# A change to a kernel

A Trainium2 kernel in raw Bass for eight cores. Each change is traced through the code before it is run; then its result is given, and at the end why.

## The inputs

From the reference program:

~~~python
kernel_name = 'mk_hybrid_d1_jaxref_1024_9a2c65'
~~~

The reference program's inputs, by name, type and shape, before any split over the cores:

~~~text
L0_attn_a_x: float32 [16, 2048, 1024]
L0_attn_a_w_q: float32 [1024, 1024]
L0_attn_a_w_k: float32 [1024, 1024]
L0_attn_a_w_v: float32 [1024, 1024]
L0_attn_a_w_o: float32 [1024, 1024]
L0_attn_b_Wqkv: float32 [1024, 3072]
L0_attn_b_bqkv: float32 [3072]
L0_attn_b_Wproj: float32 [1024, 1024]
L0_attn_b_bproj: float32 [1024]
L0_attn_b_gamma: float32 []
L0_ffn_G1_R: float32 [1, 32, 4, 32]
L0_ffn_G2_R: float32 [4, 16, 1, 16]
L0_ffn_G1_I: float32 [1, 32, 4, 32]
L0_ffn_G2_I: float32 [4, 16, 1, 16]
L0_ffn_bias_real: float32 [512]
L0_ffn_bias_imag: float32 [512]
~~~

## The kernel

This version passes the check below. Parts that the changes do not touch are left out, as marked.

~~~python
import contextlib
from math import factorial
import numpy as np
import concourse.bass as bass
import concourse.mybir as mybir
from concourse.bass_utils import run_bass_kernel_spmd
F32 = mybir.dt.float32
BF16 = mybir.dt.bfloat16
AF = mybir.ActivationFunctionType
ALU = mybir.AluOpType
AP = bass.AP
NCORE = 8
SEQ = 2
S = 2048
E = 1024
NT = 16
NPRE = 6
EPS = 1e-5
TWOPI_HI = np.float32(2 * np.pi)
D_HI = np.float32(np.float64(2 * np.pi) - np.float64(TWOPI_HI))
# ... lines 21 to 29 stand in the diff
ARENA = 210944
O_XT = 0
O_YQ = 32768
O_R3 = 65536
O_QK = O_R3
O_V = O_R3 + 32768
O_P = O_R3 + 57344
# ... lines 37 to 44 left out
O_W = O_R4
# ... lines 46 to 49 left out
O_TAB = 167936
O_XR = 184320
O_XH = 196608
O_TMP = 200704
O_R = 208896
XSLOT1 = [O_XR, O_XR + 4096, O_XR + 8192] + [O_QK + 16384 + i * 4096 for i in range(4)]
XSLOT = [O_XR, O_XR + 4096, O_XR + 8192, O_R3 + 65536]
XSLOTB = [O_XR, O_XR + 4096, O_XR + 8192, O_R3 + 57344, O_R3 + 61440]
class Tally:
    def __init__(self):
        self.n = {}
    def up(self, name, by=1):
        self.n[name] = self.n.get(name, 0) + by
# ... lines 63 to 70 stand in the diff
        "os0", "os1", "os2", "os3", "os4", "dec", "dece", "ur", "tm", "te", "sb", "mk", "mk1", "eb", "avm", "dr", "x3",
        "fPE", "fDVE", "fACT")
def build_nc():
    nc = bass.Bass("TRN2", target_bir_lowering=False)
    def din(name, shape, dt=F32):
        return nc.dram_tensor(name, shape, dt, kind="ExternalInput").ap()
    x_in = din("x", [SEQ, S, E])
    wqkv_a = din("wqkv_a", [4, 128, 6144])
# ... lines 79 to 81 left out
    wv_b = din("wv_b", [128, 8192])
    wp_b = din("wp_b", [128, 8192])
    bcol_in = din("bcol", [128, 24])
    bproj = din("bproj", [1, E])
    gam = din("gam", [1, 1])
    aexp = din("aexp", [2, 4, 512, 512])
    bexp = din("bexp", [2, 4, 512, 512])
    bffn = din("bffn", [1, E])
    out_t = nc.dram_tensor("out", [SEQ, S, E], F32, kind="ExternalOutput").ap()
    xscr = nc.dram_tensor("xscr", [SEQ, S, E], F32, kind="Internal").ap()
# ... lines 92 to 97 stand in the diff
            return es.enter_context(nc.sbuf_tensor(name, shape, dt))
        sem = {k: es.enter_context(nc.semaphore("s_" + k)) for k in SEMS}
        ar = sb("arena", [128, ARENA // 2], BF16)
        cpool = sb("cpool", [128, 8])
        identb = sb("identb", [128, 128], BF16)
        bcol = sb("bcol_s", [128, 24])
        bcolb = sb("bcolb", [128, 24], BF16)
        onesb = sb("onesb", [128, 1], BF16)
        qbias = sb("qbias", [128, 8])
        ucol = sb("ucol", [128, 8], BF16)
        c0col = sb("c0col", [128, 1])
        lngc = sb("lngc", [128, 1])
# ... lines 110 to 123 stand in the diff
            return ar[p0:p1, off // 2:off // 2 + n]
        def fv(off, n, p0=0, p1=128):
            return ar[p0:p1, off // 2:off // 2 + 2 * n].bitcast(F32)
        def bank(b, n=512, at=0):
            return ps[:, b * 512 + at:b * 512 + at + n]
        def bankb(b):
            return psb[:, b * 1024:(b + 1) * 1024]
        def xt(c, tok, n):
            return bv(O_XT + (c * 2048 + tok) * 2, n)
        def yq(s, c, at=0, n=512):
            return bv(O_YQ + (s * 4096 + c * 512 + at) * 2, n)
        def mat(off, c, at, n):
# ... lines 136 to 142 stand in the diff
        bvrep = bv(O_R, 1024)
        browf, browb = fv(O_TMP, 1024), fv(O_TMP + 4096, 1024)
        yraw, ysum = fv(O_XH, 512), fv(O_XH + 2048, 512)
        def stag(par, ab):
            return bv(O_STG + (par * 2 + ab) * 1024, 512)
        def sp_program(sy):
# ... lines 149 to 154 left out
            def shuffle(j):
                r = n.up("ro")
                par = (r - 1) % 2
                g, which, s = j // 8, (1 if j % 8 < 4 else 0), j % 4
# ... lines 159 to 190 stand in the diff
                for par in range(2):
                    sy.wait_ge(sem[f"sh{par}"], 128 * 16 * (q + 1))
                sy.wait_ge(sem["vf"], 32 * (q + 1))
                if q == 0:
                    sy.wait_ge(sem["ms"], 12 * 16)
                    sy.wait_ge(sem["bbs"], 16)
                sy.dma_start(out=bv(O_M, 6144), in_=mscr[:, :, :]).then_inc(sem["wm"], 16)
                sy.dma_start(out=browf, in_=AP(bffn.tensor, 0, [[0, 128], [1, 1024]])).then_inc(sem["brow"], 16)
# ... lines 199 to 206 left out
                sy.dma_start(out=fv(XSLOT[3], 1024), in_=x_in[q, 384:512, :]).then_inc(sem["xl3"], 16)
                if q == 0:
                    sy.wait_ge(sem["pcv"], 32)
# ... lines 210 to 233 left out
        def pool_program(g_):
# ... lines 235 to 239 left out
                    g_.wait_ge(sem[k], stage[0])
            def load_group(g):
                g_.dma_start(out=bv(O_W + (g % 2) * 12288, 6144), in_=wqkv_a[g]).then_inc(sem[f"wg{g % 2}"], 16)
# ... lines 243 to 307 stand in the diff
                                     channel_multiplier=-1).then_inc(sem["dec"], 1)
                if q == 0:
                    g_.wait_ge(sem["qm"], NPRE)
                    g_.wait_ge(sem["nma"], 16)
                    g_.wait_ge(sem["bb"], 1)
                    g_.wait_ge(sem["bbs"], 16)
# ... lines 314 to 319 stand in the diff
                                par = j % 2
                                a_, b_ = fv(O_XR + par * 4096, 512), fv(O_XR + par * 4096 + 2048, 512)
                                for jj in ((0, 1) if j == 0 else (j + 1,)):
                                    if jj < 32:
                                        kk, vv, cc = jj // 8, jj // 4 % 2, jj % 4
                                        o = O_XR + (jj % 2) * 4096
                                        g_.dma_start(out=fv(o, 512), in_=aexp[vv, cc, kk * 128:(kk + 1) * 128, :]).then_inc(sem[f"mld{jj % 2}"], 16)
# ... lines 327 to 330 left out
                                    g_.tensor_tensor(out=acc, in0=a_, in1=b_, op=ALU.mult).then_inc(sem["mm"], 1)
                                    g_.wait_ge(sem["mm"], n.up("mm"))
                                else:
                                    g_.tensor_tensor(out=prod, in0=a_, in1=b_, op=ALU.mult).then_inc(sem["mm"], 1)
                                    g_.wait_ge(sem["mm"], n.up("mm"))
                                    g_.tensor_tensor(out=acc, in0=acc, in1=prod, op=ALU.add).then_inc(sem["mm"], 1)
                                    g_.wait_ge(sem["mm"], n.up("mm"))
                        o1, o2, o3 = bv(O_R, 512), bv(O_R + 1024, 512), bv(O_R4 + 30720, 512)
                        if kc:
                            g_.wait_ge(sem["ms"], 48 * kc)
                        g_.tensor_copy(out=o1, in_=real).then_inc(sem["mo"], 1)
                        g_.tensor_tensor(out=prod, in0=real, in1=imag, op=ALU.add).then_inc(sem["mm"], 1)
                        g_.tensor_tensor(out=o3, in0=imag, in1=real, op=ALU.subtract).then_inc(sem["mo"], 1)
                        g_.wait_ge(sem["mm"], n.up("mm"))
                        g_.tensor_scalar(out=o2, in0=prod, scalar1=-1.0, scalar2=None, op0=ALU.mult).then_inc(sem["mo"], 1)
# ... lines 346 to 353 stand in the diff
                g_.wait_ge(sem["vf"], 32 * q + 32)
                load_mat(O_WO, wo_in, "wo")
                if q == 0:
                    load_mat(O_XT, wq_b, "pw1")
                    load_mat(O_XT + 16384, wk_b, "pw1")
                fence()
# ... lines 360 to 374 stand in the diff
                fence()
        def pe_program(t):
            n = Tally()
# ... lines 378 to 383 left out
            def mm(out, lhsT, rhs, c, last=7):
                return t.matmul(out, lhsT, rhs, start=(c == 0), stop=(c == last), skip_group_check=True)
# ... lines 386 to 403 left out
            def half_rope(g, j, ab, b, c):
                which, s = (1 if j < 4 else 0), j % 4
                return mm(bank(b), bv(O_W + (g % 2) * 12288 + ((which * 2 + ab) * 1024 + c * 128) * 2, 128),
                          xt(c, s * 512, 512), c)
            def weight_product(l_, r_, u, b):
                j, h = divmod(u, 2)
                for c in range(8):
                    i = mm(bank(b), mat(l_, c, j * 128, 128), mat(r_, c, h * 512, 512), c)
# ... lines 412 to 418 stand in the diff
                        t.wait_ge(sem["tea"], 48 * q + i - 1)
                    transposes(4 + i % 2, i % 2).then_inc(sem["tpa"], 1)
                    if i % 2 and i >= 3:
                        u = i // 2 - 1
                        t.wait_ge(sem["tea"], 48 * q + i - 1)
                        if u >= 2:
                            t.wait_ge(sem["va"], 8 * q + u - 1)
                        values_a(0, 2 * u, u % 2, 0)
                        values_a(0, 2 * u + 1, u % 2, 1).then_inc(sem["vf"], 1)
                t.wait_ge(sem["tea"], 48 * q + 16)
                t.wait_ge(sem["va"], 8 * q + 6)
# ... lines 430 to 447 stand in the diff
                        t.wait_ge(sem["rpm"], k - 2)
                    for ab in range(2):
# ... lines 450 to 455 stand in the diff
                    t.wait_ge(sem["pcv"], 16)
                def scores(it, kt):
                    g, pp, s = it // 8, it % 8 // 4, it % 4
                    k = q * 512 + it * 16 + kt
                    if kt == 0:
                        for par in range(2):
                            cnt = 4 * (4 * q + g) + 2 + ((s + 2 - par) // 2 if pp == 0 else 2)
# ... lines 463 to 465 left out
                    base = O_QK + ((g % 2) * 2 + pp) * 8192
# ... lines 467 to 478 left out
                def values(it, kt, way, second):
# ... lines 480 to 489 left out
                                t.wait_ge(sem["va"], 8 * (q + 1))
                                if g:
                                    t.wait_ge(sem["vd"], 24 * q + 8 * g)
                    off = O_V + (g % 2) * 12288 + kt * 768 + pp * 384
# ... lines 494 to 519 left out
                                i.then_inc(sem["qm"], 1)
# ... lines 521 to 557 left out
                    t.wait_ge(sem["pw1"], 128)
                    for u in range(16):
                        if u >= 4:
                            t.wait_ge(sem["pcv"], 16 + u - 3)
                        weight_product(O_XT, O_XT + 16384, u, u % 4).then_inc(sem["pcm"], 1)
# ... lines 563 to 568 left out
                    t.wait_ge(sem["rep"], 2)
# ... lines 570 to 572 left out
                    t.wait_ge(sem["pcv"], 32)
# ... lines 574 to 577 left out
                        t.wait_ge(sem["nmb"], 16 * q + i - 2)
                        if 16 * q + i - 3:
                            t.wait_ge(sem["teb"], 16 * q + i - 3)
                        transposes(5, 1).then_inc(sem["tpb"], 1)
# ... lines 582 to 590 left out
                        t.wait_ge(sem["nma"], 48 * q + 16 + i)
                        t.wait_ge(sem["tea"], 48 * q + 16 + i - 1)
                        if i >= 2:
                            t.wait_ge(sem["xf"], 32 * q + i - 1)
                        transposes(4, 0).then_inc(sem["tpa"], 1)
# ... lines 596 to 598 left out
                        t.wait_ge(sem["teb"], 16 * q + i - 2)
# ... lines 600 to 624 left out
                        t.wait_ge(sem["tea"], 48 * q + 16 + i)
# ... lines 626 to 631 left out
                        t.wait_ge(sem["nma"], 48 * q + 32 + i)
                        t.wait_ge(sem["tea"], 48 * q + 32 + i - 1)
                        transposes(4, (i - 1) % 2).then_inc(sem["tpa"], 1)
                    if i >= 2:
                        t.wait_ge(sem["tea"], 48 * q + 32 + i - 1)
# ... lines 637 to 658 left out
                        m.then_inc(sem["sb"], 1)
# ... lines 660 to 679 left out
        def dve_program(v):
            n = Tally()
            stage = [0]
            def fence():
                stage[0] += 1
# ... lines 685 to 707 stand in the diff
            def add_products(x_, b, b1):
                v.wait_ge(sem["fh"], n.up("fh"))
                v.tensor_tensor(out=x_, in0=ps[:, b * 512:(b + 2) * 512], in1=x_, op=ALU.add).then_inc(sem["xh"], 1)
                v.wait_ge(sem["fm"], n.up("fm"))
                v.wait_ge(sem["xh"], n.up("xh"))
                v.tensor_tensor(out=x_.rearrange("p (h c) -> p h c", h=2), in0=AP(ps, b1 * 512, [[4096, 128], [0, 2], [1, 512]]),
                                in1=x_.rearrange("p (h c) -> p h c", h=2), op=ALU.add).then_inc(sem["xf"], 1)
            def link(inst):
                inst.then_inc(sem["tv"], 1)
# ... lines 717 to 763 stand in the diff
                par, s = r % 2, j % 4
                cos_ = fv(O_TAB + s * 2048, 512)
                sin_ = fv(O_TAB + 8192 + s * 2048, 512)
                v.wait_ge(sem["qm"], r + 1)
                if r:
                    v.wait_ge(sem["ro"], r)
                v.tensor_tensor(out=tq_[0], in0=bank(pa), in1=cos_, op=ALU.mult)
                v.tensor_tensor(out=tq_[1], in0=bank(pb), in1=sin_, op=ALU.mult)
                v.tensor_tensor(out=tq_[2], in0=bank(pa), in1=sin_, op=ALU.mult)
                v.tensor_tensor(out=tq_[3], in0=bank(pb), in1=cos_, op=ALU.mult).then_inc(sem["rpm"], 1)
                v.wait_ge(sem["rpm"], r + 1)
                if r >= 2:
                    v.wait_ge(sem[f"sh{par}"], 128 * (r // 2))
# ... lines 777 to 797 stand in the diff
                        v.wait_ge(sem["yt"], q * 32 + it)
                    v.tensor_copy(out=yraw[0:64, :], in_=bank(4)[0:64, :])
# ... lines 800 to 802 left out
                def scale(it):
# ... lines 804 to 808 left out
                for it in range(32):
# ... lines 810 to 814 left out
                    if it < 24:
                        g, j = it // 8 + 1, it % 8
                        v.wait_ge(sem["vf"], 32 * q + 8 + it + 1)
                        off = O_V // 2 + (g % 2) * 6144 + 2 * j * 384
# ... lines 819 to 824 left out
                    v.tensor_copy(out=bkrep, in_=AP(bcolb, 8, [[24, 128], [1, 8], [0, 128]])).then_inc(sem["rep"], 1)
# ... lines 826 to 829 left out
                for i in range(NT + 1):
                    if i < NT:
                        x_ = fv(XSLOT[i % 4], 1024)
# ... lines 833 to 837 left out
                    if i >= 1:
                        v.wait_ge(sem["tea"], 48 * q + 16 + i)
                        at = O_XT // 2 + (i - 1) * 128
# ... lines 841 to 845 left out
                    if i >= 1:
                        x_ = fv(XSLOT[(i - 1) % 4], 1024)
# ... lines 848 to 852 left out
                            v.wait_ge(sem["tpb"], 16 * q + i - 1)
# ... lines 854 to 860 left out
                    v.wait_ge(sem["tea"], 48 * q + 32 + i + 1)
                    o = O_XT4 + (i % 2) * 2048
                    sum_parts(bv(O_XS + (i % 2) * 1024, 512), bv(o, 512), bv(o + 1024, 512))
                def add_ffn(i):
                    x_ = fv(XSLOTB[i % 5], 1024)
                    v.wait_ge(sem["pa"], 32 * q + 16 + i + 1)
                    add_products(x_, 6, (q * 68 + min((i + 3) // 4, 3) * 17) % 2)
                for s in range(4):
                    for d in range(4):
                        kt = 4 * s + d
                        u = q * 68 + s * 17 + 1 + kt
                        blk = bank(u % 2, 128, d * 128)
# ... lines 873 to 875 left out
                        v.wait_ge(sem["sb"], q * 64 + s * 16 + kt + 1)
# ... lines 877 to 883 left out
                    for qt in range(4):
                        i = 4 * s + qt
                        x_ = fv(XSLOTB[i % 5], 1024)
# ... lines 887 to 897 left out
                            v.wait_ge(sem["tpa"], 48 * q + 32 + i - 1)
# ... lines 899 to 907 left out
        def act_program(c):
            n = Tally()
            stage = [0]
            def fence():
                stage[0] += 1
# ... lines 913 to 925 stand in the diff
                c.activation(out=AP(ar, O_XT // 2 + tile * 128, [[ARENA // 2, 128], [2048, 8], [1, 128]]), in_=bankb(b),
                             func=AF.Copy).then_inc(sem["te" + a], 1)
            c.wait_ge(sem["init"], 2)
            for q in range(SEQ):
                def values_out(u):
                    c.wait_ge(sem["vf"], 32 * q + u + 1)
                    c.activation(out=AP(ar, O_V // 2 + 2 * u * 384, [[ARENA // 2, 128], [192, 4], [128, 2], [1, 64]]),
# ... lines 933 to 953 stand in the diff
                    c.wait_ge(sem["lg"], n.up("lg"))
                    c.wait_ge(sem["dec"], 1)
                    c.activation(out=dmat[:, :], in_=dmat[:, :], func=AF.Exp, scale=lngc[:, 0:1]).then_inc(sem["dece"], 1)
                    for u in range(16):
                        j, h = divmod(u, 2)
                        c.wait_ge(sem["pcm"], u + 1)
                        c.activation(out=bv(O_QK + 16384 + j * 2048 + h * 1024, 512), in_=bank(2 + u % 2),
                                     func=AF.Copy).then_inc(sem["pcv"], 1)
                for k in range(q * 512, (q + 1) * 512):
# ... lines 963 to 966 left out
                    c.activation(out=bv(O_P + (k % 6) * 2048, 1024), in_=ps[:, b * 512:(b + 2) * 512], func=AF.Exp,
                                 scale=0.125).then_inc(sem["ex"], 1)
                fence()
                if q == 0:
                    for u in range(16):
                        c.wait_ge(sem["pcm"], 16 + u + 1)
                        c.activation(out=mat(O_MQK, u // 2, (u % 2) * 512, 512), in_=bank(u % 4), func=AF.Copy).then_inc(sem["pcv"], 1)
# ... lines 974 to 985 stand in the diff
                        if (i - 3) % 4 == 3:
                            if i == 6 and q == 0:
                                c.wait_ge(sem["colv"], 1)
                            for oc in range(8):
                                c.wait_ge(sem["qpm"], n.up("qpm"))
# ... lines 991 to 996 stand in the diff
                for s in range(4):
                    u = q * 68 + s * 17
                    c.wait_ge(sem["tm"], q * 4 + s + 1)
                    c.activation(out=fv(O_TQ, 512), in_=bank(u % 2), func=AF.Identity, bias=c0col[:, 0:1]).then_inc(sem["te"], 1)
                    for kt in range(16):
                        k = q * 64 + s * 16 + kt
                        c.wait_ge(sem["sb"], k + 1)
                        if 4 * s <= kt < 4 * s + 4:
# ... lines 1005 to 1012 stand in the diff
                        i = 4 * s + qt
# ... lines 1014 to 1022 stand in the diff
        block.sync(sp_program)
        block.gpsimd(pool_program)
# ... lines 1025 to 1033 left out
def kernel(L0_attn_a_x, L0_attn_a_w_q, L0_attn_a_w_k, L0_attn_a_w_v, L0_attn_a_w_o,
# ... lines 1035 to 1041 left out
    def expand(G1, G2):
        t1 = np.transpose(G1[0], (1, 2, 0))
        Ae = np.broadcast_to(t1[:, :, None, :, None],
                             (4, 32, 16, 32, 16)).reshape(4, 512, 512)
        t2 = np.transpose(G2[:, :, 0, :], (0, 2, 1))
# ... lines 1047 to 1057 left out
    wqkv_a = np.stack([np.concatenate(split(wq, g) + split(wk, g) + [tiles(np.transpose(wv[g * 256:(g + 1) * 256]))], axis=1)
# ... lines 1059 to 1065 left out
        "wv_b": tiles(np.transpose(wb[:, 2048:3072])),
        "wp_b": tiles(np.asarray(L0_attn_b_Wproj, f32)),
# ... lines 1068 to 1083 left out
~~~

## The check

Each version is built for the chip and then run in the instruction-level simulator with its race detector on. The run must end, and the outputs must be finite and agree with the reference within bounds. A version can fail by a data race, a semaphore race, a deadlock, NaN or inf, wrong values, a read of memory that it has not written, or a refusal by the build. The simulator fills memory that was never written with NaN and refuses most reads of bytes that still belong to an earlier tile. The race detector takes semaphore waits and drains, with what follows from them, as order. Queue order serves between TensorE's matmuls and transposes, except in the row-tile case below; on another engine it does not order a compute instruction's write after an earlier compute instruction's read, whatever the distance. It also counts as data races, when nothing orders them, two engines on one PSUM bank and 32-partition quadrant, reads included; two matmuls from different row tiles of one tiling mode into one bank and quadrant; and two Pool instructions in which different Q7 cores both read or both write the same 16 partitions, the cores being counted from each operand's start partition. A wait on an engine's compute instruction covers its earlier compute instructions. Most reads of SBUF or PSUM bytes last written under another tensor's name are refused, padding included.

## Change 1, to the kernel above

~~~diff
--- before.py
+++ after.py
@@ -21,9 +21,10 @@
 D_LO = np.float32(np.float64(2 * np.pi) - np.float64(TWOPI_HI) - np.float64(D_HI))
 PI_HI = np.float32(np.pi)
 INV2PI = np.float32(1.0 / np.float64(TWOPI_HI))
-R32_64 = np.float64(10000.0) ** (np.float64(1) / 32)
-R32_HI = np.float32(R32_64)
-R32_LO = np.float32(R32_64 - np.float64(R32_HI))
+TP_A = float(np.float32(np.floor(np.float64(TWOPI_HI) * 512) / 512))
+TP_B = float(np.float32(np.float64(TWOPI_HI) - np.float64(TP_A)))
+TO_INT = 12582912.0
+FREQ = [float(np.float32(np.float64(10000.0) ** (np.float64(i) / 32))) for i in range(32)]
 CS = [float(np.float32((-1) ** k / factorial(2 * k + 1))) for k in range(11)]
 CC = [float(np.float32((-1) ** k / factorial(2 * k))) for k in range(12)]
 CVALS = [0.125, 0.03125, -0.5, -1.0]
@@ -63,8 +64,8 @@
         return self.n[name]
     def at(self, name):
         return self.n.get(name, 0)
-SEMS = ("init", "bias", "xl0", "xl1", "xl2", "xl3", "xl4", "xl5", "xl6", "bn", "ag", "nmr", "sta", "stb", "lg", "rsa", "rsb", "nma", "nmb",
-        "tpa", "tpb", "tea", "teb", "tabi", "tv", "pv", "freq", "tabg", "tabl", "wg0", "wg1", "pw0", "pw1", "pcm", "pcv",
+SEMS = ("init", "bias", "xl0", "xl1", "xl2", "xl3", "xl4", "xl5", "xl6", "bn", "sta", "stb", "lg", "veps", "rsl", "rsa", "rsb", "nma", "nmb",
+        "tpa", "tpb", "tea", "teb", "tabi", "tv", "tabg", "tabs", "tabl", "wv0", "wg0", "wg1", "pwp", "pwv", "pw1", "pcm", "pcv",
         "wvps", "mqs", "bb", "bbv", "bbs", "colm", "colv", "rep", "bprow", "vf", "va", "vd", "qm", "rpm", "ro",
         "sh0", "sh1", "sm", "ex", "av", "rc", "hv", "hf", "yn", "yt", "mld0", "mld1", "mm", "mo", "ms", "vones", "wo", "wm", "wq", "wvp",
         "brow", "om", "xo", "fh", "fm", "xh", "xsu", "xf", "pa", "pb", "vm", "ve", "qpm", "qe", "ss0", "ss1", "ss2", "ss3",
@@ -92,6 +93,7 @@
     mscr = nc.dram_tensor("mscr", [128, 4, 1536], BF16, kind="Internal").ap()
     mqkscr = nc.dram_tensor("mqkscr", [128, 8, 1024], BF16, kind="Internal").ap()
     wvpscr = nc.dram_tensor("wvpscr", [128, 8, 1024], BF16, kind="Internal").ap()
+    tabscr = nc.dram_tensor("tabscr", [2, 128, 512], F32, kind="Internal").ap()
     bbscr = nc.dram_tensor("bbscr", [1, E], F32, kind="Internal").ap()
     with contextlib.ExitStack() as es:
         def sb(name, shape, dt=F32):
@@ -110,14 +112,12 @@
         fcol = sb("fcol", [128, 1])
         bnst = sb("bnst", [128, 4 * 12])
         mv = sb("mv", [128, 8])
-        nmean = sb("nmean", [128, 2])
-        nmr = sb("nmr", [128, 2])
-        rstd = sb("rstd", [128, 8])
+        nmr = sb("nmr", [128, 4])
+        rstd = sb("rstd", [128, 4])
         recb = sb("recb", [128, 2])
         dmat = sb("dmat", [128, 128])
         ps = es.enter_context(nc.psum_tensor("ps", [128, 4096], F32))
         psb = ps[:, :].bitcast(BF16)
-        epsc = cpool[:, 7:8]
         for i, c_ in enumerate(CVALS):
             nc.const_aps.register(F32, float(np.float32(c_)), cpool[:, i:i + 1])
         def bv(off, n, p0=0, p1=128):
@@ -136,7 +136,6 @@
             return bv(off + (c * 1024 + at) * 2, n)
         tq_ = [fv(O_TMP + i * 2048, 512) for i in range(4)]
         cosg, sing = fv(O_STG, 512), fv(O_STG + 2048, 512)
-        tw = fv(O_P + 8192, 512, 0, 1)
         twt = fv(O_P + 8192, 512)
         bprow = fv(O_R4 + 28672, 1024, 0, 1)
         bkrep = bv(O_XH + 2048, 1024)
@@ -159,32 +158,33 @@
                 sy.wait_ge(sem["ro"], r)
                 for hh in range(4):
                     base = O_QK + (((g % 2) * 2 + hh // 2) * 2 + which) * 4096 + s * 1024
-                    for ab in range(2):
+                    for ab in range(1 if j < NPRE else 2):
                         p0 = (hh % 2) * 64 + ab * 32
                         sy.dma_start(out=bv(base, 512, p0, p0 + 32),
                                      in_=stag(par, ab)[32 * hh:32 * hh + 32, :]).then_inc(sem[f"sh{par}"], 16)
-            sy.dma_start(out=bcol[:, :], in_=bcol_in[:, :]).then_inc(sem["bias"], 16)
-            sy.dma_start(out=lngc[:, :], in_=AP(gam.tensor, 0, [[0, 128], [1, 1]])).then_inc(sem["bias"], 16)
-            sy.dma_start(out=bprow[:, :], in_=bproj[0:1, :]).then_inc(sem["bprow"], 16)
             for q in range(SEQ):
                 for i in range(NT):
                     if i >= 7:
                         sy.wait_ge(sem["nma"], 48 * q + i - 6)
                     sy.dma_start(out=fv(XSLOT1[i % 7], 1024), in_=x_in[q, i * 128:(i + 1) * 128, :]).then_inc(sem[f"xl{i % 7}"], 16)
                 if q == 0:
-                    sy.wait_ge(sem["tabg"], 1)
-                    for blk in range(4):
-                        for rep in range(4):
-                            for src, off in ((cosg, 0), (sing, 8192)):
-                                sy.dma_start(out=fv(O_TAB + off + blk * 2048, 512, rep * 32, rep * 32 + 32),
-                                             in_=src[blk * 32:blk * 32 + 32, :]).then_inc(sem["tabl"], 16)
+                    sy.dma_start(out=bcol[:, :], in_=bcol_in[:, :]).then_inc(sem["bias"], 16)
+                    sy.dma_start(out=lngc[:, :], in_=AP(gam.tensor, 0, [[0, 128], [1, 1]])).then_inc(sem["bias"], 16)
+                    sy.dma_start(out=bprow[:, :], in_=bproj[0:1, :]).then_inc(sem["bprow"], 16)
+                    for k, tab in ((1, sing), (0, cosg)):
+                        sy.wait_ge(sem["tabg"], 2 - k)
+                        sy.dma_start(out=tabscr[k], in_=tab).then_inc(sem["tabs"], 16)
+                        sy.wait_ge(sem["tabs"], 16 * (2 - k))
+                        for r in range(4):
+                            sy.dma_start(out=fv(O_TAB + k * 8192, 2048, r * 32, r * 32 + 32),
+                                         in_=AP(tabscr.tensor, k * 65536, [[512, 32], [16384, 4], [1, 512]])).then_inc(sem["tabl"], 16)
+                for j in range(NPRE):
+                    shuffle(j)
+                if q == 0:
+                    sy.wait_ge(sem["bbv"], 1)
+                    sy.dma_start(out=bbscr[0:1, :], in_=bprow[:, :]).then_inc(sem["bbs"], 16)
                     sy.wait_ge(sem["pcv"], 16)
                     sy.dma_start(out=wvpscr[:, :, :], in_=bv(O_QK + 16384, 8192)).then_inc(sem["wvps"], 16)
-                    sy.wait_ge(sem["bbv"], 1)
-                    sy.dma_start(out=bbscr[0:1, :], in_=bprow[:, :]).then_inc(sem["bbs"], 16)
-                for j in range(NPRE):
-                    shuffle(j)
-                if q == 0:
                     sy.wait_ge(sem["wvps"], 16)
                 for j in range(NPRE, 32):
                     shuffle(j)
@@ -243,65 +243,57 @@
             def load_mat(off, src, name):
                 for h in range(4):
                     g_.dma_start(out=bv(off + h * 4096, 2048), in_=src[:, h * 2048:(h + 1) * 2048]).then_inc(sem[name], 16)
+            def deviation(ab, slot):
+                k, r = ab * 4 + slot * 2, ab * 2 + slot
+                a = "ab"[ab]
+                g_.wait_ge(sem["st" + a], n.up("st" + a))
+                g_.tensor_scalar(out=rstd[:, r:r + 1], in0=mv[:, k + 1:k + 2], scalar1=float(EPS), scalar2=None,
+                                 op0=ALU.add).then_inc(sem["veps"], 1)
+                g_.wait_ge(sem["veps"], n.up("veps"))
+                return g_.tensor_tensor(out=rstd[:, r:r + 1], in0=rstd[:, r:r + 1], in1=cpool[:, 2:3], op=ALU.pow)
+            def deviation1(i):
+                ab, slot = i % 4 // 2, i % 2
+                deviation(ab, slot).then_inc(sem["rsl"], 1)
+                g_.wait_ge(sem["rsl"], n.up("rsl"))
+                k, r = ab * 4 + slot * 2, ab * 2 + slot
+                g_.tensor_scalar(out=nmr[:, r:r + 1], in0=mv[:, k:k + 1], scalar1=-1.0, scalar2=rstd[:, r:r + 1],
+                                 op0=ALU.mult, op1=ALU.mult).then_inc(sem["rs" + "ab"[ab]], 1)
             def value_ones():
                 g_.memset(AP(ar, O_V // 2 + 64, [[ARENA // 2, 128], [192, 64], [1, 64]]), 1.0).then_inc(sem["vones"], 1)
-            def link(inst):
-                inst.then_inc(sem["pv"], 1)
-                g_.wait_ge(sem["pv"], n.up("pv"))
-            def tw_mul(w):
-                ah, al = tw[0:1, 1:w + 1], tw[0:1, 41:41 + w]
-                sh, sl = tw[0:1, w:w + 1], tw[0:1, 40 + w:41 + w]
-                t1 = tw[0:1, 80:80 + w]; t2 = tw[0:1, 96:96 + w]
-                u1 = tw[0:1, 112:112 + w]; u2 = tw[0:1, 128:128 + w]
-                e1 = tw[0:1, 144:144 + w]
-                link(g_.tensor_scalar_mul(out=u1, in0=ah, scalar1=4097.0))
-                link(g_.tensor_tensor(out=u2, in0=u1, in1=ah, op=ALU.subtract))
-                link(g_.tensor_tensor(out=t1, in0=u1, in1=u2, op=ALU.subtract))
-                link(g_.tensor_tensor(out=t2, in0=ah, in1=t1, op=ALU.subtract))
-                sc1, sc2 = t1[:, w - 1:w], t2[:, w - 1:w]
-                link(g_.tensor_scalar(out=e1, in0=t1, scalar1=sc1, scalar2=None, op0=ALU.mult))
-                link(g_.tensor_scalar(out=u2, in0=ah, scalar1=sh, scalar2=None, op0=ALU.mult))
-                link(g_.tensor_tensor(out=e1, in0=e1, in1=u2, op=ALU.subtract))
-                for a, b in ((t1, sc2), (t2, sc1), (t2, sc2), (ah, sl), (al, sh)):
-                    link(g_.tensor_scalar(out=u1, in0=a, scalar1=b, scalar2=None, op0=ALU.mult))
-                    link(g_.tensor_tensor(out=e1, in0=e1, in1=u1, op=ALU.add))
-                link(g_.tensor_tensor(out=u1, in0=u2, in1=e1, op=ALU.add))
-                link(g_.tensor_tensor(out=t1, in0=u1, in1=u2, op=ALU.subtract))
-                link(g_.tensor_tensor(out=tw[0:1, 41 + w:41 + 2 * w], in0=e1, in1=t1, op=ALU.subtract))
-                link(g_.tensor_copy(out=tw[0:1, w + 1:2 * w + 1], in_=u1))
+            for blk in range(4):
+                if blk:
+                    g_.wait_ge(sem["tabi"], blk)
+                g_.iota(tq_[0][blk * 32:blk * 32 + 32, :], [[1, 512]], base=512 * blk, channel_multiplier=0,
+                        allow_small_or_imprecise_dtypes=True).then_inc(sem["tabi"], 1)
+            g_.wait_ge(sem["tabi"], 4)
             for i, c_ in enumerate(CVALS):
                 g_.memset(cpool[:, i:i + 1], float(np.float32(c_)))
-            g_.memset(epsc, float(EPS))
             g_.memset(onesb[:, :], 1.0)
             g_.memset(identb[:, :], 1.0).then_inc(sem["init"], 1)
             g_.wait_ge(sem["init"], 1)
             g_.affine_select(identb[:, :], identb[:, :], [[-1, 128]], ALU.is_equal, 0.0, base=0,
                              channel_multiplier=1).then_inc(sem["init"], 1)
-            load_group(0)
-            g_.memset(twt[:, 0:256], 0.0).then_inc(sem["tabi"], 1)
-            g_.wait_ge(sem["tabi"], 1)
-            g_.memset(tw[0:1, 0:1], 1.0)
-            g_.memset(tw[0:1, 1:2], float(R32_HI))
-            g_.memset(tw[0:1, 41:42], float(R32_LO)).then_inc(sem["tabi"], 1)
-            for blk in range(4):
-                g_.wait_ge(sem["tabi"], 2 + blk)
-                g_.iota(tq_[0][blk * 32:blk * 32 + 32, :], [[1, 512]], base=512 * blk, channel_multiplier=0,
-                        allow_small_or_imprecise_dtypes=True).then_inc(sem["tabi"], 1)
-            g_.wait_ge(sem["tabi"], 6)
+            g_.dma_start(out=bv(O_W + 8192, 2048), in_=wqkv_a[0, :, 4096:6144]).then_inc(sem["wv0"], 16)
             g_.iota(dmat[:, :], [[1, 128]], base=0, channel_multiplier=-1,
                     allow_small_or_imprecise_dtypes=True).then_inc(sem["dec"], 1)
-            g_.wait_ge(sem["tabi"], 6)
-            for w in (1, 2, 4, 8, 16):
-                tw_mul(w)
-            g_.tensor_copy(out=tw[0:1, 0:32], in_=tw[0:1, 0:32]).then_inc(sem["freq"], 1)
             for q in range(SEQ):
                 if q:
                     load_group(0)
                 value_ones()
-                if q == 0:
-                    load_mat(O_YQ, wv_b, "pw0")
-                    load_mat(O_YQ + 16384, wp_b, "pw0")
-                load_group(1)
+                if q:
+                    load_group(1)
+                for i in range(NT):
+                    deviation1(i)
+                    if q == 0 and i == 3:
+                        g_.dma_start(out=bv(O_W, 4096), in_=wqkv_a[0, :, 0:4096]).then_inc(sem["wg0"], 16)
+                    if q == 0 and i == 7:
+                        load_mat(O_YQ + 16384, wp_b, "pwp")
+                    if q == 0 and i == 10:
+                        for k in range(4):
+                            g_.dma_start(out=AP(ar, O_YQ // 2 + k * 256, [[ARENA // 2, 128], [1024, 8], [1, 256]]),
+                                         in_=AP(wv_b.tensor, k * 256, [[8192, 128], [1024, 8], [1, 256]])).then_inc(sem["pwv"], 16)
+                    if q == 0 and i == 13:
+                        load_group(1)
                 if q == 0:
                     g_.wait_ge(sem["dece"], 1)
                     g_.affine_select(dmat[:, :], dmat[:, :], [[1, 128]], ALU.is_ge, 0.0, base=0,
@@ -314,6 +306,9 @@
                     real, imag, prod = fv(O_R4 + 28672, 512), fv(O_XR + 8192, 512), fv(O_XR + 10240, 512)
                     j = 0
                     for kc in range(4):
+                        if kc == 2:
+                            g_.wait_ge(sem["qm"], 8)
+                            load_group(2)
                         for var in range(2):
                             acc = (real, imag)[var]
                             for c in range(4):
@@ -346,8 +341,9 @@
                         g_.wait_ge(sem["mo"], n.up("mo", 3))
                         for h, o in enumerate((o1, o2, o3)):
                             g_.dma_start(out=mscr[:, kc, 512 * h:512 * h + 512], in_=o).then_inc(sem["ms"], 16)
-                g_.wait_ge(sem["qm"], 32 * q + 8)
-                load_group(2)
+                if q:
+                    g_.wait_ge(sem["qm"], 32 * q + 8)
+                    load_group(2)
                 g_.wait_ge(sem["qm"], 32 * q + 16)
                 load_group(3)
                 g_.wait_ge(sem["qm"], 32 * q + 32)
@@ -360,15 +356,18 @@
                 g_.wait_ge(sem["brow"], 32 * (q + 1))
                 for i in range(NT + 1):
                     if i < NT:
+                        deviation(0, i % 2).then_inc(sem["rsa"], 1)
                         x_ = fv(XSLOT[i % 4], 1024)
                         g_.wait_ge(sem["nma"], 48 * q + 16 + i + 1)
                         g_.tensor_tensor(out=x_, in0=x_, in1=browf, op=ALU.add).then_inc(sem["pa"], 1)
                     if i >= 1:
+                        deviation(1, (i - 1) % 2).then_inc(sem["rsb"], 1)
                         x_ = fv(XSLOT[(i - 1) % 4], 1024)
                         g_.wait_ge(sem["nmb"], 16 * q + i)
                         g_.tensor_tensor(out=x_, in0=x_, in1=browb, op=ALU.add).then_inc(sem["pb"], 1)
                 fence()
                 for i in range(NT):
+                    deviation(0, i % 2).then_inc(sem["rsa"], 1)
                     x_ = fv(XSLOTB[i % 5], 1024)
                     g_.wait_ge(sem["nma"], 48 * q + 32 + i + 1)
                     g_.tensor_tensor(out=x_, in0=x_, in1=browf, op=ALU.add).then_inc(sem["pa"], 1)
@@ -412,7 +411,7 @@
                 return i
             t.wait_ge(sem["init"], 2)
             for q in range(SEQ):
-                t.wait_ge(sem["wg0"], 16 * n.up("wg0"))
+                t.wait_ge(sem["wg0" if q else "wv0"], 16)
                 for i in range(NT):
                     t.wait_ge(sem["nma"], 48 * q + i + 1)
                     if i >= 2:
@@ -430,18 +429,7 @@
                 values_a(0, 14, 1, 0)
                 values_a(0, 15, 1, 1).then_inc(sem["vf"], 1)
                 n.up("vf", 8)
-                if q == 0:
-                    t.wait_ge(sem["pw0"], 128)
-                    for u in range(16):
-                        if u >= 2:
-                            t.wait_ge(sem["pcv"], u - 1)
-                        weight_product(O_YQ, O_YQ + 16384, u, 2 + u % 2).then_inc(sem["pcm"], 1)
-                    t.wait_ge(sem["va"], 8)
-                    t.wait_ge(sem["rep"], 1)
-                    for h in range(2):
-                        for c in range(8):
-                            i = mm(bank(h), bvrep[:, c * 128:(c + 1) * 128], mat(O_YQ + 16384, c, h * 512, 512), c)
-                    i.then_inc(sem["bb"], 1)
+                t.wait_ge(sem["wg0"], 16 * n.up("wg0"))
                 for j in range(NPRE):
                     k = n.up("qm")
                     if j >= 2:
@@ -450,6 +438,20 @@
                         for c in range(8):
                             i = half_rope(0, j, ab, ((7, 6), (4, 5))[j % 2][ab], c)
                     i.then_inc(sem["qm"], 1)
+                if q == 0:
+                    t.wait_ge(sem["va"], 8)
+                    t.wait_ge(sem["pwp"], 64)
+                    t.wait_ge(sem["rep"], 1)
+                    for h in range(2):
+                        for c in range(8):
+                            i = mm(bank(h), bvrep[:, c * 128:(c + 1) * 128], mat(O_YQ + 16384, c, h * 512, 512), c)
+                    i.then_inc(sem["bb"], 1)
+                    for u in range(16):
+                        if u == 0:
+                            t.wait_ge(sem["pwv"], 64)
+                        if u >= 2:
+                            t.wait_ge(sem["pcv"], u - 1)
+                        weight_product(O_YQ, O_YQ + 16384, u, 2 + u % 2).then_inc(sem["pcm"], 1)
                 t.wait_ge(sem["va"], 8 * (q + 1))
                 if q == 0:
                     t.wait_ge(sem["bbv"], 1)
@@ -685,23 +687,18 @@
                 v.drain().then_inc(sem["fDVE"], 1)
                 for k in ("fPE", "fACT"):
                     v.wait_ge(sem[k], stage[0])
-            def stats(x_, ab, slot, first=False):
+            def stats(x_, ab, slot):
                 for h in range(2):
                     v.bn_stats(out=bnst[:, ab * 24 + slot * 12 + h * 6:ab * 24 + slot * 12 + h * 6 + 6],
                                in_=x_[:, h * 512:(h + 1) * 512]).then_inc(sem["bn"], 1)
                 v.wait_ge(sem["bn"], n.up("bn", 2))
                 k = ab * 4 + slot * 2
-                i = v.bn_aggr(out=mv[:, k:k + 2], in_=bnst[:, ab * 24 + slot * 12:ab * 24 + slot * 12 + 12])
-                if first:
-                    i.then_inc(sem["ag"], 1)
-                    v.wait_ge(sem["ag"], n.up("ag"))
-                    i = v.tensor_scalar(out=nmean[:, slot:slot + 1], in0=mv[:, k:k + 1], scalar1=-1.0, scalar2=None, op0=ALU.mult)
-                i.then_inc(sem["sta" if ab == 0 else "stb"], 1)
+                v.bn_aggr(out=mv[:, k:k + 2], in_=bnst[:, ab * 24 + slot * 12:ab * 24 + slot * 12 + 12]).then_inc(sem["sta" if ab == 0 else "stb"], 1)
             def norm(x_, ab, slot, xh):
-                k = ab * 4 + slot * 2
+                k, r = ab * 4 + slot * 2, ab * 2 + slot
                 a = "ab"[ab]
                 v.wait_ge(sem["rs" + a], n.up("rs" + a))
-                v.tensor_scalar(out=bv(O_XH + xh * 2048, 1024), in0=x_, scalar1=mv[:, k:k + 1], scalar2=rstd[:, k + 1:k + 2],
+                v.tensor_scalar(out=bv(O_XH + xh * 2048, 1024), in0=x_, scalar1=mv[:, k:k + 1], scalar2=rstd[:, r:r + 1],
                                 op0=ALU.subtract, op1=ALU.mult).then_inc(sem["nm" + a], 1)
             def sum_parts(out, in0, in1):
                 v.tensor_tensor(out=out, in0=in0, in1=in1, op=ALU.add).then_inc(sem["xsu"], 1)
@@ -717,47 +714,49 @@
                 v.wait_ge(sem["tv"], n.up("tv"))
             def first_stats(q, i):
                 v.wait_ge(sem[f"xl{i % 7}"], 16 * n.up(f"xl{i % 7}"))
-                if i >= 2:
-                    v.wait_ge(sem["nma"], 48 * q + i - 1)
-                stats(fv(XSLOT1[i % 7], 1024), 0, i % 2, True)
-                n.up("rsa")
+                if i >= 4:
+                    v.wait_ge(sem["nma"], 48 * q + i - 3)
+                stats(fv(XSLOT1[i % 7], 1024), i % 4 // 2, i % 2)
+                n.up("rsa" if i % 4 < 2 else "rsb")
             def tables():
                 pos, ang, red, aux = tq_[0], tq_[1], tq_[2], tq_[3]
-                v.wait_ge(sem["tabi"], 6)
-                v.wait_ge(sem["freq"], 1)
+                v.memset(twt[0:32, 0:32], 0.0).then_inc(sem["tv"], 1)
+                v.wait_ge(sem["tv"], n.up("tv"))
+                for i in range(32):
+                    m = v.memset(twt[0:1, i:i + 1], FREQ[i])
+                link(m)
                 link(v.transpose(out=twt[0:32, 256:288], in_=twt[0:32, 0:32]))
                 for blk in range(4):
-                    link(v.tensor_copy(out=fcol[blk * 32:blk * 32 + 32, :], in_=twt[0:32, 256:257]))
+                    m = v.tensor_copy(out=fcol[blk * 32:blk * 32 + 32, :], in_=twt[0:32, 256:257])
+                link(m)
+                v.wait_ge(sem["tabi"], 4)
                 link(v.tensor_scalar(out=ang, in0=pos, scalar1=fcol[:, 0:1], scalar2=None, op0=ALU.mult))
-                link(v.tensor_copy(out=red, in_=ang))
-                for k in range(21, -1, -1):
-                    M = float(np.float32(TWOPI_HI * np.float32(2.0 ** k)))
-                    link(v.tensor_single_scalar(out=aux, in_=red, scalar=M, op=ALU.is_ge))
-                    link(v.scalar_tensor_tensor(out=red, in0=aux, scalar=-M, in1=red, op0=ALU.mult, op1=ALU.add))
-                    if k in (18, 14, 10, 6):
-                        first_stats(0, 12 + (18 - k) // 4)
-                def add_multiple(c):
-                    link(v.scalar_tensor_tensor(out=red, in0=aux, scalar=c, in1=red, op0=ALU.mult, op1=ALU.add))
-                link(v.tensor_single_scalar(out=aux, in_=red, scalar=float(PI_HI), op=ALU.is_gt))
-                add_multiple(-float(TWOPI_HI))
-                link(v.tensor_tensor(out=aux, in0=ang, in1=red, op=ALU.subtract))
-                link(v.tensor_scalar_mul(out=aux, in0=aux, scalar1=float(INV2PI)))
-                add_multiple(-float(D_HI))
-                add_multiple(-float(D_LO))
-                link(v.tensor_single_scalar(out=aux, in_=red, scalar=float(PI_HI), op=ALU.is_gt))
-                add_multiple(-float(TWOPI_HI))
-                add_multiple(-float(D_HI))
-                link(v.tensor_single_scalar(out=aux, in_=red, scalar=-float(PI_HI), op=ALU.is_lt))
-                add_multiple(float(TWOPI_HI))
-                add_multiple(float(D_HI))
+                cnt = pos
+                link(v.tensor_scalar(out=aux, in0=ang, scalar1=float(INV2PI) / 2048.0, scalar2=TO_INT, op0=ALU.mult, op1=ALU.add))
+                link(v.tensor_scalar(out=aux, in0=aux, scalar1=-TO_INT, scalar2=None, op0=ALU.add))
+                link(v.scalar_tensor_tensor(out=red, in0=aux, scalar=-2048.0 * TP_A, in1=ang, op0=ALU.mult, op1=ALU.add))
+                link(v.scalar_tensor_tensor(out=red, in0=aux, scalar=-2048.0 * TP_B, in1=red, op0=ALU.mult, op1=ALU.add))
+                link(v.tensor_scalar(out=cnt, in0=red, scalar1=float(INV2PI), scalar2=TO_INT, op0=ALU.mult, op1=ALU.add))
+                link(v.tensor_scalar(out=cnt, in0=cnt, scalar1=-TO_INT, scalar2=None, op0=ALU.add))
+                link(v.scalar_tensor_tensor(out=red, in0=cnt, scalar=-TP_A, in1=red, op0=ALU.mult, op1=ALU.add))
+                link(v.scalar_tensor_tensor(out=red, in0=cnt, scalar=-TP_B, in1=red, op0=ALU.mult, op1=ALU.add))
+                link(v.scalar_tensor_tensor(out=cnt, in0=aux, scalar=2048.0, in1=cnt, op0=ALU.mult, op1=ALU.add))
+                link(v.scalar_tensor_tensor(out=red, in0=cnt, scalar=-float(D_HI), in1=red, op0=ALU.mult, op1=ALU.add))
+                link(v.scalar_tensor_tensor(out=red, in0=cnt, scalar=-float(D_LO), in1=red, op0=ALU.mult, op1=ALU.add))
                 link(v.tensor_tensor(out=aux, in0=red, in1=red, op=ALU.mult))
+                first_stats(0, 0)
+                first_stats(0, 1)
                 link(v.tensor_scalar(out=sing, in0=aux, scalar1=CS[10], scalar2=None, op0=ALU.mult))
                 for k in range(9, 0, -1):
                     link(v.scalar_tensor_tensor(out=sing, in0=sing, scalar=CS[k], in1=aux, op0=ALU.add, op1=ALU.mult))
-                link(v.scalar_tensor_tensor(out=sing, in0=sing, scalar=CS[0], in1=red, op0=ALU.add, op1=ALU.mult))
+                    if k % 2 == 0:
+                        first_stats(0, 6 - k // 2)
+                v.scalar_tensor_tensor(out=sing, in0=sing, scalar=CS[0], in1=red, op0=ALU.add, op1=ALU.mult).then_inc(sem["tabg"], 1)
                 link(v.tensor_scalar(out=cosg, in0=aux, scalar1=CC[11], scalar2=None, op0=ALU.mult))
                 for k in range(10, 0, -1):
                     link(v.scalar_tensor_tensor(out=cosg, in0=cosg, scalar=CC[k], in1=aux, op0=ALU.add, op1=ALU.mult))
+                    if k % 2 == 0:
+                        first_stats(0, 11 - k // 2)
                 v.tensor_scalar_add(out=cosg, in0=cosg, scalar1=CC[0]).then_inc(sem["tabg"], 1)
             def rope(j, pa, pb):
                 r = n.up("ro") - 1
@@ -777,21 +776,22 @@
                 v.tensor_tensor(out=stag(par, 0), in0=tq_[0], in1=tq_[1], op=ALU.subtract)
                 v.tensor_tensor(out=stag(par, 1), in0=tq_[2], in1=tq_[3], op=ALU.add).then_inc(sem["ro"], 1)
             v.wait_ge(sem["init"], 2)
-            v.wait_ge(sem["bias"], 32)
             for q in range(SEQ):
-                for i in range(NT if q else 12):
+                if q == 0:
+                    tables()
+                for i in range(0 if q else 11, NT):
                     first_stats(q, i)
                 if q == 0:
+                    v.wait_ge(sem["bias"], 32)
                     link(v.tensor_copy(out=bcolb[:, :], in_=bcol[:, :]))
                     v.tensor_copy(out=bvrep, in_=AP(bcolb, 16, [[24, 128], [1, 8], [0, 128]])).then_inc(sem["rep"], 1)
-                    tables()
-                    v.wait_ge(sem["tabl"], 16 * 32)
+                    v.wait_ge(sem["tabl"], 16 * 8)
                 for j in range(NPRE):
                     rope(j, *((7, 6), (4, 5))[j % 2])
-                    if j == 0 and q == 0:
-                        v.wait_ge(sem["bb"], 1)
-                        v.wait_ge(sem["bprow"], 16)
-                        v.tensor_tensor(out=bprow, in0=ps[0:1, 0:1024], in1=bprow, op=ALU.add).then_inc(sem["bbv"], 1)
+                if q == 0:
+                    v.wait_ge(sem["bb"], 1)
+                    v.wait_ge(sem["bprow"], 16)
+                    v.tensor_tensor(out=bprow, in0=ps[0:1, 0:1024], in1=bprow, op=ALU.add).then_inc(sem["bbv"], 1)
                 def take(it):
                     v.wait_ge(sem["av"], q * 512 + 16 * (it + 1))
                     if q * 32 + it:
@@ -913,13 +913,6 @@
                 c.drain().then_inc(sem["fACT"], 1)
                 for k in ("fPE", "fDVE"):
                     c.wait_ge(sem[k], stage[0])
-            def deviation(ab, slot):
-                k = ab * 4 + slot * 2
-                a = "ab"[ab]
-                c.wait_ge(sem["st" + a], n.up("st" + a))
-                c.activation(out=rstd[:, k:k + 1], in_=mv[:, k + 1:k + 2], func=AF.Ln, bias=epsc).then_inc(sem["lg"], 1)
-                c.wait_ge(sem["lg"], n.up("lg"))
-                c.activation(out=rstd[:, k + 1:k + 2], in_=rstd[:, k:k + 1], func=AF.Exp, scale=-0.5).then_inc(sem["rs" + a], 1)
             def turn(ab, b, tile):
                 a = "ab"[ab]
                 c.wait_ge(sem["tp" + a], n.up("tp" + a))
@@ -933,21 +926,25 @@
                                  in_=bank(u % 2), func=AF.Copy).then_inc(sem["va"], 1)
                 for i in range(NT + 1):
                     if i < NT:
-                        slot = i % 2
-                        deviation(0, slot)
-                        c.wait_ge(sem["rsa"], n.at("sta"))
-                        c.activation(out=nmr[:, slot:slot + 1], in_=nmean[:, slot:slot + 1], func=AF.Copy,
-                                     scale=rstd[:, 2 * slot + 1:2 * slot + 2]).then_inc(sem["nmr"], 1)
-                        c.wait_ge(sem["nmr"], n.up("nmr"))
+                        r, rs = i % 4, "rs" + "ab"[i % 4 // 2]
+                        c.wait_ge(sem[rs], n.up(rs))
                         if i >= 2:
                             c.wait_ge(sem["tpa"], 48 * q + i - 1)
-                        c.activation(out=bv(O_XH + slot * 2048, 1024), in_=fv(XSLOT1[i % 7], 1024), func=AF.Identity,
-                                     scale=rstd[:, 2 * slot + 1:2 * slot + 2], bias=nmr[:, slot:slot + 1]).then_inc(sem["nma"], 1)
+                        c.activation(out=bv(O_XH + i % 2 * 2048, 1024), in_=fv(XSLOT1[i % 7], 1024), func=AF.Identity,
+                                     scale=rstd[:, r:r + 1], bias=nmr[:, r:r + 1]).then_inc(sem["nma"], 1)
                     if i >= 1:
                         turn(0, 4 + (i - 1) % 2, i - 1)
                     if i >= 4 and i % 2 == 0:
                         values_out(i // 2 - 2)
                 values_out(7)
+                for j in range(NPRE):
+                    r = n.up("ro", 1 if j else 1 + 26 * q)
+                    par, which, s = (r - 1) % 2, (1 if j < 4 else 0), j % 4
+                    c.wait_ge(sem["ro"], r)
+                    for hh in range(4):
+                        p0 = (hh % 2) * 64 + 32
+                        c.dma_start(out=bv(O_QK + ((hh // 2) * 2 + which) * 4096 + s * 1024, 512, p0, p0 + 32),
+                                    in_=stag(par, 1)[32 * hh:32 * hh + 32, :]).then_inc(sem[f"sh{par}"], 16)
                 if q == 0:
                     c.wait_ge(sem["bias"], 32)
                     c.activation(out=lngc[:, :], in_=lngc[:, :], func=AF.Ln).then_inc(sem["lg"], 1)
@@ -974,12 +971,8 @@
                 for i in range(NT + 3):
                     if i >= 3:
                         turn(1, 5, i - 3)
-                    if 2 <= i <= NT + 1:
-                        deviation(1, i % 2)
                     if 1 <= i <= NT:
                         turn(0, 4, i - 1)
-                    if i < NT:
-                        deviation(0, i % 2)
                     if i >= 3:
                         c.wait_ge(sem["vm"], n.up("vm"))
                         c.activation(out=mat(O_VB, i - 3, 0, 1024), in_=ps[:, 3072:4096], func=AF.Copy).then_inc(sem["ve"], 1)
@@ -991,6 +984,8 @@
                                 c.activation(out=yq((i - 3) // 4, oc), in_=bank((0, 1, 6, 7)[oc % 4]), func=AF.Identity,
                                              bias=qbias[:, oc:oc + 1]).then_inc(sem["qe"], 1)
                 fence()
+                n.up("rsa", 32)
+                n.up("rsb", 16)
                 def turn_b(i):
                     c.wait_ge(sem["tpa"], n.up("tpa"))
                     c.activation(out=bv(O_XT4 + (i % 2) * 2048, 1024), in_=bankb(4), func=AF.Copy).then_inc(sem["tea"], 1)
@@ -1005,8 +1000,6 @@
                             c.wait_ge(sem["mk"], q * 16 + kt + 1)
                         c.activation(out=bv(O_PT + kt * 1024, 512), in_=bank((u + 1 + kt) % 2), func=AF.Exp,
                                      scale=0.03125).then_inc(sem["eb"], 1)
-                        if s and kt == 2:
-                            deviation(0, (4 * s - 1) % 2)
                     if s:
                         turn_b(4 * s - 2)
                     for qt in range(4):
@@ -1014,9 +1007,7 @@
                         if qt < 3:
                             if i >= 1:
                                 turn_b(i - 1)
-                            deviation(0, i % 2)
                 turn_b(14)
-                deviation(0, 1)
                 turn_b(15)
                 fence()
         block = es.enter_context(nc.Block())
~~~

### Trace

1. Hunks in order.
 - Constants: `TP_A`, `TP_B`, `TO_INT`, `FREQ` replace `R32_*`.
 - Semaphores: adds `veps rsl tabs wv0 pwp pwv`; drops `ag nmr pv freq pw0`.
 - Buffers: adds DRAM `tabscr`; `nmr` and `rstd` become [128,4]; `nmean`, `epsc`, `tw` go.
 - SP: shuffles half of each early rope; bias loads move after the x loads; tables go through `tabscr`.
 - Pool: takes over the standard deviation (`deviation`, `deviation1`), splits the group 0 load, moves the weight loads, and moves `load_group(2)` into the kc loop when q = 0.
 - PE: new first wait per q; ropes now precede the bias product and weight products.
 - DVE: four statistics slots; new range reduction; tables run first.
 - ACT: loses `deviation`, gains half of the early shuffles.

2. Table build. `tabi` reaches 4 by four iotas with a wait between each, and DVE waits 4. The frequency row is zeroed, `tv` is waited for, then 32 memsets run with `link(m)` on the last, which covers the earlier ones. `sing` increments `tabg` to 1 and `cosg` to 2. SP waits 1, then 2, and stores each table; `tabs` is waited at 16, then 32, before the reloads. Eight reloads give `tabl` = 128, which matches `16 * 8`. The source pattern takes row blk*32+p to partition p, block blk, as the old copies did. `stag` overlies `cosg`/`sing`, but rope follows the `tabl` wait, and those DMAs followed `tabs`.

3. Do the interleaved statistics cover each tile once? The sine loop at k = 8, 6, 4, 2 calls tiles 2 to 5, the cosine loop at k = 10 to 2 calls 6 to 10, the direct calls do 0 and 1, and the remainder is `range(11, NT)`. Tile 7 needs its second `xl0` load, which needs `nma` 1, obtained from tile 0 with no dependence on the tables. SP's last x load needs `nma` 9, reached before `tabg` 2. No cycle shows.

4. Phase 1 slots. Tile i uses r = i % 4. At tile 4, DVE waits `nma` ≥ 48q + 1, so ACT has finished tile 0's reads of `rstd[:,0]` and `nmr[:,0]`, and through `rsa` Pool has finished with `mv`. At tile 15 the wait is 12, which covers tile 11. `rsl` orders Pool's `nmr` after `rstd`. `cpool[:,2:3]` holds -0.5, is written before the `init` memset, and Pool waited for `init`; the operand sits in SBUF, where Pool may read. The Trainium skill does not say whether Pool accepts `pow`.

5. Semaphore accounting. Per q, phase 1 gives 8 `rsa` and 8 `rsb`; phase 2 gives 16 and 16; phase 3 gives 16 `rsa`. DVE calls `n.up` for phase 1's; ACT adds 32 and 16 for the later ones. The totals agree at 40 and 24. In phase 2 Pool's deviation for tile i rewrites the slot of i-2, and Pool waited `nma` 48q+16+i-1 in its own iteration i-2, after that norm. Some DVE lines there are left out.

6. ACT's shuffle half. Per rope, four SP and four ACT DMAs give 8*16 = 128 on `sh{par}`, which matches rope's `128 * (r // 2)`. ACT's count for `ro` goes 1 to 6, then 6 + 27 = 33 at q = 1, which is correct. DVE's ropes need only PE's `qm` and `tabl`, neither of which waits for ACT's later work.

7. PE reorder at q = 0. Ropes use banks 7, 6, 4, 5; the bias product uses banks 0 and 1 after `va` 8; weight products use banks 2 and 3 after `pwv`. `pwp` at 64 is four transfers, and `pwv` at 64 is four. `load_group(2)` waits `qm` 8, so all group 0 ropes have read the buffer.

8. Now the split weight load. At q = 0, `wv0` covers bytes 8192 to 12288 of group buffer 0, the value part, and PE waits 16 before `values_a`. `wg0` gets 16 from the q/k part, and PE waits `16 * n.up("wg0")` = 16 before the ropes. Both halves are covered.

9. And at q = 1? Pool runs `load_group(0)`, one DMA of all 6144 elements into `O_W`, incrementing `wg0`. By then `wg0` holds 16 from group 0 and 16 from group 2, so this load brings it to 48. PE's new line is `t.wait_ge(sem["wg0" if q else "wv0"], 16)`. With 32 already there, that wait passes at once. The removed line was `t.wait_ge(sem["wg0"], 16 * n.up("wg0"))`, which would give 48 here. The counting line now stands after the last `values_a` of the phase, just before the ropes.

10. Does something else order the q = 1 load before `values_a(0, 0)`? PE waits `nma` ≥ 49, which comes from ACT after `rsa`, which Pool increments in `deviation1(0)`, issued after `load_group(0)`. That chain orders only the issue of the DMA. The Trainium skill on DMA says data is known to have landed only once the full completion increment has arrived, and no printed instruction on that chain waits for `wg0` at 48. `fence()` precedes the issue, so it does not help either. The write of buffer 0's value part and the PE reads of it are unordered, even if the transfer finishes long before in simulated time. The body of `values_a` is left out, but its first argument is group 0, and the `wv0` wait at q = 0 guards exactly those bytes.

11. Remaining places: `load_group(1)` at q = 1 is read in later groups under counts not printed. The `bprow` area is reused by `real` only after `bb` and `bbs`, as before.

12. Weighing: the one definite fault is the literal 16 on `wg0` in the second sequence. It exists on every schedule because no wait ties the read to completion. Values may well be right in timing, so the race detector is the likely first reporter. Acceptance of `pow` on Pool is the other uncertainty. The forecast is a data race on the group 0 weight buffer at q = 1.

Verdict before the run: it fails with a data race (chance of passing: 8 in 100).

### Result

The version failed with a data race.

~~~text
RaceCondition: Single-core race (core 0)
READ(arena) without proper synchronization with prior op WRITE(arena) that updates s_wg0 to 48, but this READ only waited on s_wg0 >= 32. The prior op is SDMA packets on SWDGE queue 0 (qPoolDynamic) engines 0,1,2,3,4,5,6,7,8,9,10,11,12,13,14,15 (#101 on engine 0).
Prior Instruction I-1636 :  PL DMACopy out=[dt.bfloat16@arena_set+67584:[[105472, 128], [1, 6144]]] in=[dt.float32@wqkv_a_set:[[6144, 128], [1, 6144]]] queue=qPoolDynamic mode=Copy oob_is_err=True cce_op=AluOpType.bypass single_packet=False ant_dge_precooked=False  update:S[s_wg0]+=16
Current Instruction I-12592 :  PE Matmult out=[dt.float32@ps_set:[[4096, 128], [1, 256]]] in=[dt.bfloat16@arena_set+71680:[[105472, 128], [1, 256]], dt.bfloat16@arena_set:[[105472, 128], [1, 128]]] start_tensor_calc=True stop_tensor_calc=False tile_size=(128, 128) tile_position=(0, 0) 
~~~

## Trying a fix

Step 9 found it, with step 10: I-1636 is the second sequence's group 0 load, raising s_wg0 to 48; Matmult I-12592 reads its value part, covered only to 32. The early wait must demand the next load's count without advancing the tally, since the later `n.up` does that.

~~~diff
--- before.py
+++ after.py
@@ -412,5 +412,5 @@
             t.wait_ge(sem["init"], 2)
             for q in range(SEQ):
-                t.wait_ge(sem["wg0" if q else "wv0"], 16)
+                t.wait_ge(sem["wg0" if q else "wv0"], 16 * (n.at("wg0") + 1))
                 for i in range(NT):
                     t.wait_ge(sem["nma"], 48 * q + i + 1)
~~~

At q = 0 the tally is 0, so the wait on `wv0` stays 16. At q = 1 the tally should be 2, as the message's 32 suggests, so `wg0` is awaited at 48 before `values_a`; the later wait repeats 48. Pool issues that load before `deviation1(0)`, so no cycle arises. The remaining risk is a fault hidden later in q = 1, or wrong values from the new tables or `pow`. Chance of passing: 86 in 100.

The patched version passed the check.

The run confirms the cure: with `n.at` counted in, the early wait tracks the pending load, and the check passes; the patched version was not run on a chip. The forecast's tally of 2 rested on left-out PE lines. The wait stands at the top of the sequence, as before the change, so at q = 1 it also holds PE's first transposes, which do not read the weights; the split load at q = 0 is kept. No printed line shows another place to mend. No hunk of the change was tested alone.

## Why change 1 failed

The deciding rule is in the Trainium skill on DMA: data has landed only at the full completion increment. A semaphore that is never reset needs a threshold that grows with each load.

Before the change, `t.wait_ge(sem["wg0"], 16 * n.up("wg0"))` stood ahead of the first `values_a` in both sequences, and protected the value weights.

A chip could multiply by whatever the buffer held before the load; how likely that is in time was not measured.

The trace in hindsight. Steps 8 to 10 decided it, and they hold. The recounts hold too: `tabl` 128, tiles 0 to 15 once each, `rsa` 40 and `rsb` 24, `ro` 33. One sentence of step 6 is false: the ropes need more than `qm` and `tabl`, since from the third rope on `rope` also waits `sh{par}`, and ACT's own DMAs now raise half of that count for the early ropes. No cycle follows, because ACT issues each rope's DMAs once `ro` is reached, before the rope two later waits for them. Step 10 rested on the left-out body of `values_a`, which the operand of the message's Matmult bears out. Step 4's doubt over `pow` on Pool and step 11's left-out counts for `load_group(1)` are settled for this check by the patched version's pass; the pass includes the build for the chip, but it does not show what a chip would compute.

To carry over. When a load is split for the first trip of a loop and its wait is moved, recompute the semaphore's value on the second trip: a fixed threshold on a counter that never resets may already be met by older loads.
